# A change to a kernel

A Trainium2 kernel in raw Bass. Each change is traced through the code before it is run; then its result is given, and at the end why.

## The inputs

From the reference program:

~~~python
kernel_name = 'mk_adj_ffn_d2_adj_r2_b73b27'
~~~

The reference program's inputs, by name, type and shape:

~~~text
x: float32 [512, 128]
adj: int32 [512, 512]
L0_gnn_h_neigh: float32 [512, 128]
L0_gnn_Wq: float32 [128, 128]
L0_gnn_bq: float32 [128]
L0_gnn_Wk: float32 [128, 128]
L0_gnn_bk: float32 [128]
L0_gnn_Wv: float32 [128, 128]
L0_gnn_bv: float32 [128]
L0_gnn_Wo: float32 [128, 128]
L0_gnn_bo: float32 [128]
L0_gnn_E: float32 [2, 128]
L0_ffn_W1: float32 [128, 512]
L0_ffn_b1: float32 [512]
L0_ffn_Wg: float32 [512, 8]
L0_ffn_bg: float32 [8]
L0_ffn_Wd: float32 [8, 512, 128]
L0_ffn_bd: float32 [8, 128]
L1_gnn_Wq: float32 [128, 128]
L1_gnn_Wk: float32 [128, 128]
L1_ffn_Wg: float32 [128, 8]
L1_ffn_bg: float32 [8]
L1_ffn_W1: float32 [8, 128, 512]
L1_ffn_b1: float32 [8, 512]
L1_ffn_W2: float32 [8, 512, 128]
L1_ffn_b2: float32 [8, 128]
~~~

## The kernel

This version passes the check below. Parts that the changes do not touch are left out, as marked.

~~~python
from contextlib import ExitStack
import concourse.bass as bass
from concourse import mybir
F32 = mybir.dt.float32
F32R = mybir.dt.float32r
BF16 = mybir.dt.bfloat16
I32 = mybir.dt.int32
U32 = mybir.dt.uint32
ALU = mybir.AluOpType
ACT = mybir.ActivationFunctionType
AX = mybir.AxisListType.X
P = 128
N = 512
T = N // P
D = 128
H = 8
# ... lines 17 to 19 left out
HID = 512
KT = HID // P
E = 8
EH = E // 2
LN_EPS = 1e-5
COS_EPS = 1e-4
# ... lines 26 to 28 left out
BLOCK = 32
# ... lines 30 to 43 left out
N_ROWS = _place(ROWS, [("bv", 2 * P), ("bo", D), ("bg0", E), ("bg1", E), ("iota", E)])
N_CHUNKS = 2 * KT + 2 * E
# ... lines 46 to 52 stand in the diff
PROJ = {"k0": 2, "k1": 3, "q0": 5, "k": 6, "q": 7}
PROJ_NO = {name: i for i, name in enumerate(PROJ)}
V_BANKS = [2, 3]
MT_BANKS = [4, 5, 7, 3]
# ... lines 57 to 63 stand in the diff
        def sem(name):
            return ctx.enter_context(nc.semaphore(name))
        ps = ctx.enter_context(nc.psum_tensor("ps", [P, 8, 512], F32))
        x_sb = sb("x_sb", [P, T, D])
# ... lines 68 to 74 stand in the diff
        w_lo = sb("w_lo", [P, SLOTS, 512], F32R)
        mask = sb("mask", [P, T, N], BF16)
        maskT = sb("maskT", [P, T, N], BF16)
        identb = sb("identb", [P, P], BF16)
        sel = sb("sel", [P, E, P], F32R)
# ... lines 80 to 83 left out
        big = sb("big", [P, 16, 512])
        h_hi = sb("h_hi", [P, KT, 512], F32R)
        h_lo = sb("h_lo", [P, KT, 512], F32R)
        xbo = sb("xbo", [P, T, D])
        x1 = sb("x1", [P, T, D])
        x2 = sb("x2", [P, T, D])
        x3 = sb("x3", [P, T, D])
        xf = sb("xf", [P, T, D])
        f_sb = sb("f_sb", [P, T, D + 2])
        xn = sb("xn", [P, T, D])
        xT = sb("xT", [P, N])
        xT_hi = sb("xT_hi", [P, N], F32R)
        xT_lo = sb("xT_lo", [P, N], F32R)
        attn = sb("attn", [P, T, D])
# ... lines 98 to 103 stand in the diff
        base = sb("base", [P, N_POWERS])
        root = sb("root", [P, N_POWERS])
# ... lines 106 to 109 left out
        rec = sb("rec", [P, 2 * H])
        logit = sb("logit", [P, T, E])
        top = sb("top", [P, T, E])
        topi = sb("topi", [P, T, E], U32)
        topf = sb("topf", [P, T, E])
# ... lines 115 to 121 stand in the diff
        ss = sb("ss", [P, T, 2])
# ... lines 123 to 130 stand in the diff
        proj_hi = h_hi[:, 0:2, :]
# ... lines 132 to 138 stand in the diff
            a, b = EARLY[name]
            w = (b - a) // n
            return early_sb[:, a + i * w:a + (i + 1) * w]
        def l_(name, i=0, n=1):
            a, b = LATE[name]
            w = (b - a) // n
            return late_sb[:, a + i * w:a + (i + 1) * w]
        def early_cols(first, last):
            return slice(EARLY[first][0], EARLY[last][1])
        def r_(name):
            return rows_sb[:, ROWS[name][0]:ROWS[name][1]]
        def tok(t):
            return slice(t * P, (t + 1) * P)
        ident = e_("ident")
        names = """ld_x ld_base ld_all ld_keys ld_wv ld_late ld_rows ld_bias st_out
            mask_made msg_made identb_made sel_made ln1 ln2 ln4 fr
# ... lines 155 to 170 stand in the diff
            old = c - SLOTS
            if old < 0:
                return
            if old < WD_CHUNKS:
                eng.wait_ge(S["gm2"], 2 * T)
            elif (old - WD_CHUNKS) % 2 == 0:
                eng.wait_ge(S["h_mm"], KT * ((old - WD_CHUNKS) // 2 + 1))
            else:
                eng.wait_ge(S["y_mm"], (old - WD_CHUNKS) // 2 + 1)
        @block.sync
        def _(sp):
            sp.dma_start(x_sb[:, :, :], x.rearrange("(t p) d -> p t d", p=P)).then_inc(S["ld_x"], 16)
            c = early_cols("e1", "wk0")
            sp.dma_start(early_sb[:, c], early[:, c]).then_inc(S["ld_keys"], 16)
            c = early_cols("ident", "wq0")
            sp.dma_start(early_sb[:, c], early[:, c]).then_inc(S["ld_base"], 16)
            c = early_cols("wk", "fb1")
            sp.dma_start(early_sb[:, c], early[:, c]).then_inc(S["ld_all"], 16)
# ... lines 189 to 191 left out
            sp.dma_start(early_sb[:, c], early[:, c]).then_inc(S["ld_wv"], 16)
            for t in range(1, T):
                sp.dma_start(adj_sb[:, t, :], adj_t[t]).then_inc(ld_adj[t], 16)
            def stack(dst, src, p):
                sp.dma_start(dst.bitcast(F32), src.bitcast(F32)).then_inc(stacked[p], 16)
            for p in range(1, PAIRS):
                for part_, blocks in ((proj_hi, (0, 2)), (proj_lo, (1,))):
                    sp.wait_ge(S["pr_hi" if part_ is proj_hi else "pr_lo"], PROJ_NO["k"] + 1)
                    sp.wait_ge(S["zeroed_k"], 1)
# ... lines 201 to 206 left out
                sp.wait_ge(S["pr_hi"], PROJ_NO["q"] + 1)
                for b in range(2):
                    stack(q_st[b * BLOCK:(b + 1) * BLOCK, p, :], proj_hi[src, 1, :], p)
# ... lines 210 to 216 stand in the diff
                    sp.wait_ge(S["split"], c - STAGES + 1)
                sp.dma_start(stage[:, c % STAGES, :], chunks[c]).then_inc(ld_stage[c % STAGES], 16)
        @block.gpsimd
        def _(pool):
            nc.gpsimd.memset(minus_half[:, :], -0.5)
            nc.gpsimd.memset(one_row[:, :], 1.0)
            nc.gpsimd.memset(k_st[0:3 * BLOCK, 2:H, :].bitcast(F32), 0.0).then_inc(S["zeroed_k"], 1)
# ... lines 224 to 227 left out
            nc.gpsimd.memset(wT_st[:, :].bitcast(F32), 0.0).then_inc(S["zeroed"], 1)
            def power(name):
                a, b = POWER[name]
                pool.wait_ge(S["power_in"], POWER_NO[name] + 1)
                nc.gpsimd.tensor_tensor(root[:, a:b], base[:, a:b], minus_half[:, 0:b - a], ALU.pow)\
                    .then_inc(S["power_out"], 1)
            def split(c):
                pool.wait_ge(ld_stage[c % STAGES], 16 * (c // STAGES + 1))
                chunk_free(pool, c)
                raw, hi, lo = stage[:, c % STAGES, :], w_hi[:, c % SLOTS, :], w_lo[:, c % SLOTS, :]
# ... lines 238 to 247 stand in the diff
            def add_part(e):
# ... lines 249 to 254 stand in the diff
                if c == 0:
                    pool.wait_ge(S["ld_late"], 16)
                    wg = l_("wg0").rearrange("p (k e) -> p k e", k=KT)
                    nc.gpsimd.tensor_scalar(wg_st[:, :, 0:E], wg, 1.0, 0.0, ALU.mult, ALU.add)\
                        .then_inc(S["wg_hi"], 1)
# ... lines 260 to 283 stand in the diff
                split(c)
            for e in range(2, E - 1):
                add_part(e)
        @block.scalar
        def _(act):
            act.dma_start(rows_sb[:, :], rows.partition_broadcast(P)).then_inc(S["ld_rows"], 16)
            act.wait_ge(S["zeroed"], 1)
            nc.scalar.activation(warm[:, :], minus_half[:, 0:1], ACT.Exp).then_inc(S["warmed"], 1)
            def key_ones(heads):
                b = slice(3 * BLOCK, 4 * BLOCK)
                col = slice(3 * BLOCK + heads.start, 3 * BLOCK + heads.stop)
                nc.scalar.copy(k_st[b, heads, :], ident[b, col].unsqueeze(2)
                               .to_broadcast([BLOCK, heads.stop - heads.start, N])).then_inc(S["ones_made"], 1)
# ... lines 297 to 315 left out
            for h in range(H):
# ... lines 317 to 326 left out
                if h == 4:
                    nc.scalar.copy(o_sb[:, :], ps[:, 7, :]).then_inc(S["o_copied"], 1)
            act.wait_ge(S["warmed"], 1)
            nc.scalar.activation(warm[:, :], warm[:, :], ACT.Gelu).then_inc(S["warmed"], 1)
            act.wait_ge(S["pv1"], 4)
            act.wait_ge(S["o_tr"], 1)
            for i in range(2):
                nc.scalar.copy(o_sb[:, half_cols(i)], ps[:, 7, half_cols(i)]).then_inc(S["o_copied"], 1)
            for i in range(2):
                act.wait_ge(S["at_tr"], i + 1)
                nc.scalar.copy(xT[:, half_cols(i)], ps[:, 2 + i, 0:2 * P]).then_inc(S["at_copied"], 1)
            for i in range(2):
                act.wait_ge(S["xT2_tr"], i + 1)
                nc.scalar.copy(xT[:, half_cols(i)], ps[:, i, 0:2 * P]).then_inc(S["xT2"], 1)
            for c in range(KT):
                act.wait_ge(S["h0_mm"], c + 1)
                nc.scalar.activation(hf[:, c, :], ps[:, 3 + c, :], ACT.Gelu,
                                     bias=e_("hb1", c, KT)).then_inc(S["h0_act"], 1)
            act.wait_ge(S["lg0_mm"], 1)
# ... lines 346 to 376 stand in the diff
                    act.wait_ge(S["h_mm"], i + 1)
                    if i >= KT:
                        act.wait_ge(S["h_lo_s"], i - KT + 1)
                    nc.scalar.activation(hf[:, c, :], ps[:, (c + 1) % 4, :], ACT.Gelu,
                                         bias=e_("fb1", i, E * KT)).then_inc(S["h_act"], 1)
            def broadcast_copy(e):
# ... lines 383 to 388 stand in the diff
            hidden(2)
            broadcast_copy(0)
# ... lines 391 to 395 left out
            for t in range(T):
                act.wait_ge(S["out_made"], t + 1)
                act.dma_start(out[tok(t), :], x3[:, t, :]).then_inc(S["st_out"], 16)
            act.wait_ge(S["st_out"], 16 * T)
        @block.vector
        def _(dve):
            steps = {"n": 0, "stats": 0}
            def then(ins):
                steps["n"] += 1
                ins.then_inc(S["chain_v"], 1)
                dve.wait_ge(S["chain_v"], steps["n"])
            def power(name):
                dve.wait_ge(S["power_out"], POWER_NO[name] + 1)
                return root[:, POWER[name][0]:POWER[name][1]]
            def statistics(src, tiles):
                for t in tiles:
                    last = nc.vector.bn_stats(out=stats[:, t, :], in_=src[:, t, :])
                last.then_inc(S["stat_made"], len(tiles))
                steps["stats"] += len(tiles)
            def variances(tiles, name):
                dve.wait_ge(S["stat_made"], steps["stats"])
                for t in tiles:
                    last = nc.vector.bn_aggr(out=mv[:, t, :], in_=stats[:, t, :])
                then(last)
                a, b = POWER[name]
                nc.vector.tensor_scalar(base[:, a:b], mv[:, tiles[0]:tiles[-1] + 1, 1], LN_EPS, None, ALU.add)\
                    .then_inc(S["power_in"], 1)
            def scaled(src, dst, tiles, name, done):
                rstd = power(name)
# ... lines 425 to 431 stand in the diff
            dve.wait_ge(S["ld_x"], 16)
            statistics(x_sb, range(T))
            variances(range(T), "ln1")
            dve.wait_ge(S["ld_keys"], 16)
            nc.vector.tensor_scalar(msgT[:, :], e_("hnT"), e_("e1"), None, ALU.add).then_inc(S["msg_made"], 1)
# ... lines 437 to 447 left out
            def row_max(p, i):
# ... lines 449 to 451 left out
                nc.vector.tensor_tensor_reduce(out=ps[:, n % 2, :], in0=ps[:, n % 2, :], in1=mask[:, t, :],
                                               scale=1.0, scalar=-3e38, op0=ALU.add, op1=ALU.max,
# ... lines 454 to 503 left out
            nc.vector.tensor_tensor(xbo[:, :, :], x_sb[:, :, :], r_("bo").unsqueeze(1).to_broadcast([P, T, D]),
                                    ALU.add)
# ... lines 506 to 511 stand in the diff
            for half in range(2):
                normalise(1, half, half)
            for i in range(2):
                dve.wait_ge(S["op_mm"], i + 1)
                nc.vector.tensor_tensor(x1[:, 2 * i:2 * i + 2, :], ps[:, 4 + i, 0:2 * P].rearrange(
                    "p (t d) -> p t d", t=2), xbo[:, 2 * i:2 * i + 2, :], ALU.add).then_inc(S["x1_made"], 1)
# ... lines 518 to 522 left out
            nc.vector.tensor_copy(den[:, 0:1], rec[:, 0:1]).then_inc(S["lone_made"], 1)
            for c in range(KT):
                dve.wait_ge(S["h0_act"], c + 1)
                nc.vector.tensor_copy(h_hi[:, c, :], hf[:, c, :]).then_inc(S["h0_hi"], 1)
                dve.wait_ge(S["h0_hi"], c + 1)
                nc.vector.tensor_tensor(h_lo[:, c, :], hf[:, c, :], h_hi[:, c, :], ALU.subtract)\
                    .then_inc(S["h0_lo"], 1)
            def logits_top(x_, bias, x_lo=None):
                then(nc.vector.tensor_tensor(logit[:, :, :], x_, bias.unsqueeze(1).to_broadcast([P, T, E]), ALU.add))
                if x_lo is not None:
                    then(nc.vector.tensor_tensor(logit[:, :, :], logit[:, :, :], x_lo, ALU.add))
                for t in range(T):
                    last = nc.vector.max(out=top[:, t, :], in_=logit[:, t, :])
                then(last)
# ... lines 537 to 541 left out
            dve.wait_ge(S["lg0_tr"], 1)
            lg = ps[:, 6, 0:2 * T * E].rearrange("p (t e) -> p t e", t=T)
            logits_top(lg[:, :, 0:E], r_("bg0"), lg[:, :, E:2 * E])
            nc.vector.tensor_tensor(prob[:, :, :], logit[:, :, :], top[:, :, 0:1].to_broadcast([P, T, E]),
                                    ALU.subtract).then_inc(S["lg0_shift"], 1)
# ... lines 547 to 549 left out
            then(nc.vector.reciprocal(prec[:, :], psum_[:, :]))
            for t in range(T):
                last = nc.vector.tensor_scalar(gate[:, t, 0:E], r_("iota"), topf[:, t, 0:1], prec[:, t:t + 1],
# ... lines 553 to 596 stand in the diff
                    dve.wait_ge(S["h_act"], i + 1)
                    if e >= 1:
                        dve.wait_ge(S["y_mm"], e)
                    nc.vector.tensor_copy(h_hi[:, c, :], hf[:, c, :]).then_inc(S["h_hi_s"], 1)
                    dve.wait_ge(S["h_hi_s"], i + 1)
# ... lines 602 to 609 stand in the diff
                dve.wait_ge(S["lg1_tanh"], 1)
                nc.vector.tensor_scalar(w01[:, :, 0], psum_[:, :], -0.5, 0.5, ALU.mult, ALU.add)
                then(nc.vector.tensor_scalar(w01[:, :, 1], psum_[:, :], 0.5, 0.5, ALU.mult, ALU.add))
                for t in range(T):
                    last = nc.vector.tensor_scalar(oh[:, t, :], r_("iota"), topf[:, t, 1:2], w01[:, t, 1:2],
                                                   ALU.is_equal, ALU.mult)
                    nc.vector.tensor_scalar(prob[:, t, :], r_("iota"), topf[:, t, 0:1], w01[:, t, 0:1],
                                            ALU.is_equal, ALU.mult)
                then(nc.vector.tensor_copy(den[:, 0:1], rec[:, 0:1]))
                for b in (0, BLOCK):
# ... lines 620 to 629 stand in the diff
                if e >= 3:
                    dve.wait_ge(S["acc_made"], e - 1)
                dst = acc[:, :] if e == 0 else part[:, e % 2, :]
                ins = nc.vector.tensor_tensor(dst, ps[:, 4 + e % 2, :], wb[:, e, :], ALU.mult)
                ins.then_inc(S["part_made"], 1)
                if e == 0:
                    dve.wait_ge(S["part_made"], 1)
                    nc.vector.tensor_copy(den[:, 0:1], rec[:, 0:1]).then_inc(S["acc_made"], 1)
# ... lines 638 to 652 left out
        def _(pe):
            def mm(out_, lhsT, rhs, start=True, stop=True):
# ... lines 655 to 661 stand in the diff
                pe.wait_ge(S["ld_rows"], 16)
                pe.wait_ge(S["zeroed"], 1)
# ... lines 664 to 805 left out
            def three_terms(out_, a_hi, a_lo, b_hi, b_lo, start, stop):
                mm(out_, a_hi, b_hi, start=start, stop=False)
# ... lines 808 to 845 stand in the diff
                    mm(ps[0:2 * E, 7, :], wg_st[:, k, :], h_hi[:, k, :], k == 0, False)
                    last = mm(ps[0:2 * E, 7, :], wg_st[:, k, :], h_lo[:, k, :], False, k == KT - 1)
                last.then_inc(S["lg0_mm"], 1)
            def logits_back(_):
                pe.wait_ge(S["lg0_copied"], 1)
                for t in range(T):
# ... lines 852 to 895 stand in the diff
                return (WD_CHUNKS + 2 * e + 1) % SLOTS
# ... lines 897 to 909 stand in the diff
                    pe.wait_ge(S["part_made"], e - 1)
                s = w2_slot(e)
                for c in range(KT):
                    pe.wait_ge(S["h_lo_s"], e * KT + c + 1)
                    last = three_terms(ps[:, 4 + e % 2, :], w_hi[:, s, tok(c)], w_lo[:, s, tok(c)], h_hi[:, c, :],
                                       h_lo[:, c, :], c == 0, c == KT - 1)
                last.then_inc(S["y_mm"], 1)
            def broadcast_weights(e):
# ... lines 918 to 933 stand in the diff
            pe.wait_ge(S["sel_made"], 1)
            broadcast_weights(0)
            broadcast_weights(1)
            expert_out(1)
            for e in range(3, E + 1):
                if e < E:
                    hidden(e)
                broadcast_weights(e - 1)
# ... lines 942 to 948 stand in the diff
            pe.wait_ge(S["part_made"], E)
            for t in range(T):
                last = mm(ps[:, 6, tok(t)], part[:, (E - 1) % 2, tok(t)], ident, False, t == T - 1)
            last.then_inc(S["fin_mm"], 1)
def _layout(inputs):
# ... lines 954 to 972 left out
    sel = np.zeros((P, E, P), f)
    for e in range(E):
        sel[e, e] = sel[BLOCK + e, e] = 1.0
    early = {
# ... lines 977 to 991 left out
    late = {
# ... lines 993 to 999 left out
    rows = {
# ... lines 1001 to 1006 left out
    return {
        "x": g["x"],
        "adj": g["adj"],
# ... lines 1010 to 1016 stand in the diff
    import numpy as np
# ... lines 1018 to 1029 left out
~~~

## The check

Each version is built for the chip and then run in the instruction-level simulator with its race detector on. The run must end, and the outputs must be finite and agree with the reference within bounds. A version can fail by a data race, a semaphore race, a deadlock, NaN or inf, wrong values, a read of memory that it has not written, or a refusal by the build. The simulator fills memory that was never written with NaN and refuses most reads of bytes that still belong to an earlier tile.

## Change 1, to the kernel above

~~~diff
--- before.py
+++ after.py
@@ -46,7 +46,8 @@
 WD_CHUNKS = 2 * KT
 SLOTS = 12
 STAGES = 4
-POWERS = [("ln1", T), ("ln2a", 2), ("ln2b", 2), ("f0", 1), ("f1", 1), ("f2", 1), ("f3", 1), ("ln4", T)]
+POWERS = [("ln1", T), ("ln2a", 2), ("ln2b", 2), ("f0", 1), ("f1", 1), ("f2", 1), ("f3", 1),
+          ("ln4a", 2), ("ln4b", 2)]
 POWER = {}
 N_POWERS = _place(POWER, POWERS)
 POWER_NO = {name: i for i, (name, _) in enumerate(POWERS)}
@@ -57,7 +58,8 @@
 A_LEAD = 3
 STACK_DMAS = 9
 WARM0 = 10
-def build(nc, x, adj, early, late, rows, biases, chunks, out):
+EARLY_SPLITS = 5
+def build(nc, x, adj, early, late, rows, bd, b2, chunks, out):
     with ExitStack() as ctx:
         def sb(name, shape, dt=F32):
             return ctx.enter_context(nc.sbuf_tensor(name, shape, dt))
@@ -68,7 +70,8 @@
         early_sb = sb("early_sb", [P, N_EARLY])
         late_sb = sb("late_sb", [P, N_LATE])
         rows_sb = sb("rows_sb", [P, N_ROWS])
-        bias_sb = sb("bias_sb", [E, 2 * D])
+        b2_sb = sb("b2_sb", [E, D])
+        bd_st = sb("bd_st", [P, E * D], F32R)
         stage = sb("stage", [P, STAGES, 512])
         adj_sb = stage[:, :, :].bitcast(I32)
         w_hi = sb("w_hi", [P, SLOTS, 512], F32R)
@@ -98,6 +101,8 @@
         o_sb = sb("o_sb", [P, N])
         acc = o_sb
         part = sb("part", [P, 2, N])
+        bd_sb = part[0:2 * BLOCK, :, :].rearrange("p a b -> p (a b)")
+        idle = sb("idle", [P, P], BF16)
         squares = sb("squares", [P, 2 * T, D], BF16)
         stats = sb("stats", [P, T, 6])
         mv = sb("mv", [P, T, 2])
@@ -115,7 +120,6 @@
         prob = sb("prob", [P, T, E])
         psum_ = sb("psum_", [P, T])
         gate = sb("gate", [P, T, 64])
-        gateT = sb("gateT", [E, N])
         wT_st = sb("wT_st", [P, N], F32R)
         w01 = sb("w01", [P, T, 2])
         oh = sb("oh", [P, T, E])
@@ -123,8 +127,10 @@
         rs = sb("rs", [P, T, 2])
         prec = sb("prec", [P, T])
         warm = sb("warm", [P, 1])
+        wg1_st = sb("wg1_st", [P, 2 * E], F32R)
         wg_st = sb("wg_st", [P, KT, 2 * E], F32R)
         lgT = sb("lgT", [2 * E, N])
+        gateT = lgT[0:E, :]
         one_row = sb("one_row", [1, P])
         lone = sb("lone", [P, T])
         diag = xbo
@@ -132,7 +138,7 @@
         proj_lo = h_lo[:, 0:2, :]
         hf = big[:, 0:KT, :]
         prob2 = big[:, 0:T, :]
-        kqn = big[:, 4:6, :].rearrange("p a (b c) -> p (a b) c", c=2 * D)
+        kqn = big[:, 4, :].rearrange("p (b c) -> p b c", c=D)
         kqT = big[:, 6:8, :]
         wb = big[:, 8:16, :]
         def e_(name, i=0, n=1):
@@ -155,16 +161,17 @@
             pr_mm pr_hi pr_lo v_mm v_made xT1_tr xT1 mt_tr mt_made
             sa rowmax negm_made nm_tr nm_in sb_mm exp1 pv1 o_copied o_tr o_normed
             at_tr at_copied op_mm x1_made xT2_tr xT2 h0_mm h0_act h0_hi h0_lo lg0_mm lg0_shift lg0_exp gate0
-            g0_tr g0_copied bd_mm gm2 combined xbd_made
-            lone_made diag_made f_tr f_copied kq_mm kq_ss kq_max kq_root kq_normed kq_tr kq_copied at2_mm exp2 pv2 x3_made
+            gm2 combined xc_made
+            lone_made diag_made f_tr f_copied kq_mm q_copied kq_ss kq_max kq_root kq_normed kq_tr kq_copied at2_mm exp2 pv2 x3_made
             xT4_tr xT4_hi xT4_lo xT4 h_mm h_act h_hi_s h_lo_s y_mm lg1_mm lg1_d lg1_tanh gate1
             w_tr w_st wb_mm wb_made part_made acc_made fin_mm out_made
-            power_in power_out split wd_free w1_free w2_free chain_v chain_g pool_chain zeroed zeroed_k zeroed_w ones_made wg_hi wg_made lg0_copied lg0_tr warmed stat_made""".split()
+            power_in power_out split wd_free w1_free w2_free chain_v chain_g pool_chain zeroed zeroed_k zeroed_w ones_made wg_hi wg_made wg1_hi wg1_made bd_hi bd_made ld_bd lg1_copied lg1_tr fs_made lg0_copied lg0_tr warmed stat_made""".split()
         S = {n: sem(n) for n in names}
         ld_adj = [sem(f"ld_adj{t}") for t in range(T)]
         stacked = [sem(f"stacked{p}") for p in range(PAIRS)]
         ld_stage = [sem(f"ld_stage{i}") for i in range(STAGES)]
         block = ctx.enter_context(nc.Block())
+        old, new = slice(0, (T - 1) * P), slice((T - 1) * P, N)
         def half_cols(i):
             return slice(2 * i * P, 2 * (i + 1) * P)
         def chunk_free(eng, c):
@@ -210,7 +217,8 @@
                 sp.wait_ge(S["pr_lo"], PROJ_NO["q"] + 1)
                 stack(q_st[2 * BLOCK:3 * BLOCK, p, :], proj_lo[src, 1, :], p)
             sp.dma_start(late_sb[:, :], late).then_inc(S["ld_late"], 16)
-            sp.dma_start(bias_sb[:, :], biases).then_inc(S["ld_bias"], 16)
+            sp.dma_start(bd_sb, bd.partition_broadcast(2 * BLOCK)).then_inc(S["ld_bd"], 16)
+            sp.dma_start(b2_sb[:, :], b2).then_inc(S["ld_bias"], 16)
             sp.wait_ge(S["mask_made"], T)
             for c in range(N_CHUNKS):
                 if c >= STAGES:
@@ -238,10 +246,7 @@
                 nc.gpsimd.tensor_scalar(hi, raw, 1.0, 0.0, ALU.mult, ALU.add).then_inc(S["pool_chain"], 1)
                 pool.wait_ge(S["pool_chain"], c + 1)
                 nc.gpsimd.tensor_tensor(lo, raw, hi, ALU.subtract).then_inc(S["split"], 1)
-            pool.wait_ge(S["zeroed"], 1)
             def norms(t):
-                pool.wait_ge(S["kq_ss"], t + 1)
-                nc.gpsimd.tensor_scalar(rs[:, t, :], ss[:, t, :], COS_EPS ** 2, None, ALU.max).then_inc(S["kq_max"], 1)
                 pool.wait_ge(S["kq_max"], t + 1)
                 nc.gpsimd.tensor_tensor(rs[:, t, :], rs[:, t, :], minus_half[:, 0:2], ALU.pow)\
                     .then_inc(S["kq_root"], 1)
@@ -249,6 +254,7 @@
                 pool.wait_ge(S["part_made"], e + 1)
                 pool.wait_ge(S["acc_made"], e)
                 nc.gpsimd.tensor_tensor(acc[:, :], acc[:, :], part[:, e % 2, :], ALU.add).then_inc(S["acc_made"], 1)
+            pool.wait_ge(S["zeroed"], 1)
             power("ln1")
             for c in range(SLOTS):
                 split(c)
@@ -260,24 +266,25 @@
                     pool.wait_ge(S["wg_hi"], 1)
                     nc.gpsimd.tensor_tensor(wg_st[:, :, E:2 * E], wg, wg_st[:, :, 0:E], ALU.subtract)\
                         .then_inc(S["wg_made"], 1)
+                    nc.gpsimd.tensor_scalar(wg1_st[:, 0:E], l_("wg1"), 1.0, 0.0, ALU.mult, ALU.add)\
+                        .then_inc(S["wg1_hi"], 1)
+                    pool.wait_ge(S["wg1_hi"], 1)
+                    nc.gpsimd.tensor_tensor(wg1_st[:, E:2 * E], l_("wg1"), wg1_st[:, 0:E], ALU.subtract)\
+                        .then_inc(S["wg1_made"], 1)
             power("ln2a")
             power("ln2b")
             pool.wait_ge(S["lone_made"], 1)
             for t in range(T):
                 last = nc.gpsimd.tensor_tensor(diag[:, t, :], ident, lone[:, t:t + 1].to_broadcast([P, P]), ALU.mult)
             last.then_inc(S["diag_made"], 1)
-            power("f0")
-            power("f1")
-            norms(0)
-            power("f2")
-            norms(1)
-            power("f3")
-            norms(2)
-            norms(3)
-            for c in range(SLOTS, SLOTS + 4):
+            for t in range(T):
+                power(f"f{t}")
+                norms(t)
+            for c in range(SLOTS, SLOTS + EARLY_SPLITS):
                 split(c)
-            power("ln4")
-            for c in range(SLOTS + 4, N_CHUNKS - 2):
+            power("ln4a")
+            power("ln4b")
+            for c in range(SLOTS + EARLY_SPLITS, N_CHUNKS - 2):
                 split(c)
             add_part(1)
             for c in range(N_CHUNKS - 2, N_CHUNKS):
@@ -346,31 +353,45 @@
             nc.scalar.copy(lgT[:, :], ps[0:2 * E, 7, :]).then_inc(S["lg0_copied"], 1)
             act.wait_ge(S["lg0_shift"], 1)
             nc.scalar.activation(prob[:, :, :], prob[:, :, :], ACT.Exp).then_inc(S["lg0_exp"], 1)
-            for t in range(T):
+            def features_copy(t):
                 act.wait_ge(S["f_tr"], t + 1)
-                nc.scalar.copy(xT[:, tok(t)], ps[:, 4, 0:P]).then_inc(S["f_copied"], 1)
+                nc.scalar.copy(xT[:, tok(t)], ps[:, 7, 0:P]).then_inc(S["f_copied"], 1)
+            def lengths(t):
                 act.wait_ge(S["kq_mm"], t + 1)
                 for i in range(2):
                     last = nc.scalar.activation(squares[:, 2 * t + i, :], ps[:, 5, i * D:(i + 1) * D], ACT.Square,
                                                 accum_out=ss[:, t, i:i + 1])
                 last.then_inc(S["kq_ss"], 1)
+                nc.scalar.copy(kqT[:, 1, tok(t)], ps[:, 5, 2 * D:3 * D]).then_inc(S["q_copied"], 1)
+            def keys_normed(t):
                 act.wait_ge(S["kq_root"], t + 1)
-                for i in range(2):
-                    last = nc.scalar.activation(kqn[:, t, i * D:(i + 1) * D], ps[:, 5, i * D:(i + 1) * D], ACT.Copy,
-                                                scale=rs[:, t, i:i + 1])
-                last.then_inc(S["kq_normed"], 1)
+                nc.scalar.activation(kqn[:, t, :], ps[:, 5, 0:D], ACT.Copy, scale=rs[:, t, 0:1])\
+                    .then_inc(S["kq_normed"], 1)
                 act.wait_ge(S["kq_tr"], t + 1)
-                nc.scalar.copy(kqT[:, :, tok(t)], ps[:, 6, 0:2 * P].rearrange("p (a b) -> p a b", a=2))\
-                    .then_inc(S["kq_copied"], 1)
-            for j in range(T):
-                act.wait_ge(S["at2_mm"], j + 1)
-                nc.scalar.activation(prob2[:, j, :], ps[:, j, :], ACT.Exp).then_inc(S["exp2"], 1)
+                nc.scalar.copy(kqT[:, 0, tok(t)], ps[:, 6, 0:P]).then_inc(S["kq_copied"], 1)
+            def attend(i, j, bank, cols):
+                act.wait_ge(S["at2_mm"], i + 1)
+                nc.scalar.activation(prob2[:, j, cols], ps[:, bank, cols], ACT.Exp, scale=rs[:, j, 1:2])\
+                    .then_inc(S["exp2"], 1)
+            for t in range(T - 1):
+                features_copy(t)
+                lengths(t)
+                keys_normed(t)
+            t = T - 1
+            attend(0, 0, 2, old)
+            features_copy(t)
+            attend(1, 1, 3, old)
+            lengths(t)
+            attend(2, 2, 4, old)
+            keys_normed(t)
+            attend(3, t, 7, slice(0, N))
+            for j in range(t):
+                attend(4 + j, j, 2 + j, new)
             act.wait_ge(S["warmed"], 2)
             nc.scalar.activation(warm[:, :], warm[:, :], ACT.Gelu).then_inc(S["warmed"], 1)
-            act.wait_ge(S["xT4_tr"], 1)
-            nc.scalar.copy(xT_hi[:, :], ps[:, 0, :]).then_inc(S["xT4_hi"], 1)
-            act.wait_ge(S["xT4_lo"], 1)
-            nc.scalar.copy(xT[:, :], ps[:, 0, :]).then_inc(S["xT4"], 1)
+            for i in range(2):
+                act.wait_ge(S["xT4_tr"], i + 1)
+                nc.scalar.copy(xT_hi[:, half_cols(i)], ps[:, 4 + i, 0:2 * P]).then_inc(S["xT4_hi"], 1)
             def hidden(e):
                 for c in range(KT):
                     i = e * KT + c
@@ -383,6 +404,8 @@
                 act.wait_ge(S["wb_mm"], e + 1)
                 nc.scalar.copy(wb[:, e, :], ps[:, 6 + e % 2, :]).then_inc(S["wb_made"], 1)
             hidden(0)
+            act.wait_ge(S["lg1_mm"], 1)
+            nc.scalar.copy(lgT[:, :], ps[0:2 * E, 6, :]).then_inc(S["lg1_copied"], 1)
             act.wait_ge(S["lg1_d"], 1)
             nc.scalar.activation(psum_[:, :], psum_[:, :], ACT.Tanh, scale=0.5).then_inc(S["lg1_tanh"], 1)
             hidden(1)
@@ -425,7 +448,8 @@
                 for i, t in enumerate(tiles):
                     nc.vector.tensor_scalar(dst[:, t, 0:D], src[:, t, :], mv[:, t, 0:1], rstd[:, i:i + 1],
                                             ALU.subtract, ALU.mult).then_inc(done, 1)
-            nc.vector.memset(squares[:, 0, :], 0.0).then_inc(S["zeroed_w"], 1)
+            nc.vector.memset(idle[:, :], 0.0).then_inc(S["zeroed_w"], 1)
+            nc.vector.memset(bd_st[2 * BLOCK:P, :].bitcast(F32), 0.0).then_inc(S["zeroed_w"], 1)
             def normalise_rows(src, dst, tiles, name, done):
                 variances(tiles, name)
                 scaled(src, dst, tiles, name, done)
@@ -506,6 +530,11 @@
             dve.wait_ge(S["ld_late"], 16)
             nc.vector.tensor_copy(sel[:, :, :], l_("sel").rearrange("p (e m) -> p e m", e=E))\
                 .then_inc(S["sel_made"], 1)
+            both, low = slice(0, 2 * BLOCK), slice(BLOCK, 2 * BLOCK)
+            dve.wait_ge(S["ld_bd"], 16)
+            then(nc.vector.tensor_copy(bd_st[both, :], bd_sb))
+            nc.vector.tensor_tensor(bd_st[low, :], bd_sb[low, :], bd_st[low, :], ALU.subtract)\
+                .then_inc(S["bd_made"], 1)
             nc.vector.tensor_scalar(lone[:, :], mx[:, :, 0], LEAST_MAX, None, ALU.is_lt)
             for half in range(2):
                 normalise(0, half, 7)
@@ -553,44 +582,59 @@
                                                ALU.is_equal, ALU.mult)
             last.then_inc(S["gate0"], 1)
             dve.wait_ge(S["gate0"], 1)
-            dve.wait_ge(S["g0_tr"], 1)
-            nc.vector.tensor_copy(gateT[:, :], ps[0:E, 6, :]).then_inc(S["g0_copied"], 1)
-            dve.wait_ge(S["bd_mm"], 1)
-            nc.vector.tensor_tensor(x1[:, :, :], x1[:, :, :], ps[:, 7, :].rearrange("p (t d) -> p t d", t=T),
-                                    ALU.add).then_inc(S["xbd_made"], 1)
-            dve.wait_ge(S["xbd_made"], 1)
-            def combine(t):
-                for half in range(2):
-                    dve.wait_ge(S["gm2"], 2 * t + half + 1)
-                    for e in range(half * EH, (half + 1) * EH):
-                        ins = nc.vector.scalar_tensor_tensor(
-                            out=x2[:, t, :], in0=ps[:, 2 * (t % 2) + half, (e % EH) * D:(e % EH + 1) * D],
-                            scalar=gate[:, t, e:e + 1], in1=(x1 if e == 0 else x2)[:, t, :],
-                            op0=ALU.mult, op1=ALU.add)
-                        if e < E - 1:
-                            then(ins)
-                ins.then_inc(S["combined"], 1)
-                dve.wait_ge(S["combined"], t + 1)
+            def combine(t, half):
+                dve.wait_ge(S["gm2"], 2 * t + half + 1)
+                for e in range(half * EH, (half + 1) * EH):
+                    ins = nc.vector.scalar_tensor_tensor(
+                        out=x2[:, t, :], in0=ps[:, 2 * ((t + 1) % 2) + half, (e % EH) * D:(e % EH + 1) * D],
+                        scalar=gate[:, t, e:e + 1], in1=(x1 if e == 0 else x2)[:, t, :],
+                        op0=ALU.mult, op1=ALU.add)
+                    if e < E - 1:
+                        then(ins)
+                if half:
+                    ins.then_inc(S["combined"], 1)
+                    dve.wait_ge(S["combined"], t + 1)
+            def bound(t):
+                dve.wait_ge(S["kq_ss"], t + 1)
+                a = POWER[f"f{t}"][0]
+                nc.vector.scalar_tensor_tensor(out=rs[:, t, :], in0=base[:, a:a + 1].to_broadcast([P, 2]),
+                                               scalar=COS_EPS ** 2, in1=ss[:, t, :], op0=ALU.mult, op1=ALU.max)\
+                    .then_inc(S["kq_max"], 1)
             for t in range(T):
-                combine(t)
+                combine(t, 0)
+                if t:
+                    scaled(x2, f_sb, [t - 1], f"f{t - 1}", S["fr"])
+                    bound(t - 1)
+                combine(t, 1)
                 statistics(x2, [t])
-                normalise_rows(x2, f_sb, [t], f"f{t}", S["fr"])
+                variances([t], f"f{t}")
+                nc.vector.tensor_scalar(xn[:, t, :], x2[:, t, :], mv[:, t, 0:1], None, ALU.subtract)\
+                    .then_inc(S["xc_made"], 1)
+            scaled(x2, f_sb, [T - 1], f"f{T - 1}", S["fr"])
+            bound(T - 1)
             dve.wait_ge(S["fr"], T)
-            then(nc.vector.scalar_tensor_tensor(out=xf[:, :, :], in0=f_sb[:, :, 0:D], scalar=0.5, in1=x2[:, :, :],
-                                                op0=ALU.mult, op1=ALU.add))
-            dve.wait_ge(S["pv2"], T)
-            then(nc.vector.reciprocal(rec[:, 0:T], ps[:, 4:8, D]))
-            for t in range(T + 1):
-                if t < T:
-                    nc.vector.scalar_tensor_tensor(out=x3[:, t, :], in0=ps[:, 4 + t, 0:D], scalar=rec[:, t:t + 1],
+            nc.vector.scalar_tensor_tensor(out=xf[:, :, :], in0=f_sb[:, :, 0:D], scalar=0.5, in1=x2[:, :, :],
+                                           op0=ALU.mult, op1=ALU.add).then_inc(S["fs_made"], 1)
+            dve.wait_ge(S["fs_made"], 1)
+            for i in range(2):
+                dve.wait_ge(S["pv2"], i + 1)
+                a = ps[:, i, 0:2 * (D + 2)].rearrange("p (t d) -> p t d", t=2)
+                tiles = [2 * i, 2 * i + 1]
+                then(nc.vector.reciprocal(rec[:, 2 * i:2 * i + 2], a[:, :, D]))
+                for k, t in enumerate(tiles):
+                    nc.vector.scalar_tensor_tensor(out=x3[:, t, :], in0=a[:, k, 0:D], scalar=rec[:, t:t + 1],
                                                    in1=xf[:, t, :], op0=ALU.mult, op1=ALU.add)\
                         .then_inc(S["x3_made"], 1)
-                if t >= 1:
-                    dve.wait_ge(S["x3_made"], t)
-                    statistics(x3, [t - 1])
-            normalise_rows(x3, xn, range(T), "ln4", S["ln4"])
-            dve.wait_ge(S["xT4_hi"], 1)
-            nc.vector.tensor_tensor(xT_lo[:, :], ps[:, 0, :], xT_hi[:, :], ALU.subtract).then_inc(S["xT4_lo"], 1)
+                for t in tiles:
+                    dve.wait_ge(S["x3_made"], t + 1)
+                    statistics(x3, [t])
+                variances(tiles, "ln4a" if i == 0 else "ln4b")
+            scaled(x3, xn, [0, 1], "ln4a", S["ln4"])
+            scaled(x3, xn, [2, 3], "ln4b", S["ln4"])
+            for i in range(2):
+                dve.wait_ge(S["xT4_hi"], i + 1)
+                nc.vector.tensor_tensor(xT_lo[:, half_cols(i)], ps[:, 4 + i, 0:2 * P], xT_hi[:, half_cols(i)],
+                                        ALU.subtract).then_inc(S["xT4_lo"], 1)
             def split_hidden(e):
                 for c in range(KT):
                     i = e * KT + c
@@ -602,8 +646,9 @@
                     nc.vector.tensor_tensor(h_lo[:, c, :], hf[:, c, :], h_hi[:, c, :], ALU.subtract)\
                         .then_inc(S["h_lo_s"], 1)
             def routing():
-                dve.wait_ge(S["lg1_mm"], 1)
-                logits_top(ps[:, 6, 0:T * E].rearrange("p (t e) -> p t e", t=T), r_("bg1"))
+                dve.wait_ge(S["lg1_tr"], 1)
+                lg = ps[:, 7, 0:2 * T * E].rearrange("p (t e) -> p t e", t=T)
+                logits_top(lg[:, :, 0:E], r_("bg1"), lg[:, :, E:2 * E])
                 nc.vector.tensor_tensor(psum_[:, :], top[:, :, 1], top[:, :, 0], ALU.subtract)\
                     .then_inc(S["lg1_d"], 1)
                 top_numbers()
@@ -620,10 +665,10 @@
                     last = nc.vector.tensor_tensor(gate[:, :, b:b + E], prob[:, :, :], oh[:, :, :], ALU.add)
                 last.then_inc(S["gate1"], 1)
                 dve.wait_ge(S["w_tr"], 1)
-                then(nc.vector.tensor_copy(wT_st[0:64, :], ps[0:64, 7, :]))
-                nc.vector.tensor_copy(gateT[:, :], ps[0:E, 7, :])
+                then(nc.vector.tensor_copy(wT_st[0:64, :], ps[0:64, 6, :]))
+                nc.vector.tensor_copy(gateT[:, :], ps[0:E, 6, :])
                 b = slice(BLOCK, 2 * BLOCK)
-                nc.vector.tensor_tensor(wT_st[b, :], ps[b, 7, :], wT_st[b, :], ALU.subtract).then_inc(S["w_st"], 1)
+                nc.vector.tensor_tensor(wT_st[b, :], ps[b, 6, :], wT_st[b, :], ALU.subtract).then_inc(S["w_st"], 1)
             def weigh(e):
                 dve.wait_ge(S["y_mm"], e + 1)
                 dve.wait_ge(S["wb_made"], e + 1)
@@ -655,7 +700,7 @@
                 return nc.tensor.matmul(out_, lhsT, rhs, start=start, stop=stop, skip_group_check=True)
             def keep_warm(count, bank):
                 for _ in range(count):
-                    mm(ps[:, bank, :], squares[:, 0, :], squares[:, 0, :].unsqueeze(1).to_broadcast([P, 4, P]))
+                    mm(ps[:, bank, :], idle[:, :], idle[:, :].unsqueeze(1).to_broadcast([P, 4, P]))
             def project(name, w, src):
                 mm(ps[:, PROJ[name], :], w, src).then_inc(S["pr_mm"], 1)
             def values(i):
@@ -808,38 +853,59 @@
                 mm(out_, a_hi, b_lo, start=False, stop=False)
                 return mm(out_, a_lo, b_hi, start=False, stop=stop)
             def experts_tile(t, after):
+                bank = 2 * ((t + 1) % 2)
                 if t >= 2:
                     pe.wait_ge(S["combined"], t - 1)
                 for half in range(2):
+                    mm(ps[:, bank + half, :], sel[:, 0, :], bd_st[:, half * EH * D:(half + 1) * EH * D], True, False)
                     for k in range(KT):
                         c = 2 * k + half
-                        if t == 0:
-                            pe.wait_ge(S["h0_lo"], k + 1)
-                            pe.wait_ge(S["split"], c + 1)
-                        last = three_terms(ps[:, 2 * (t % 2) + half, :], h_hi[:, k, tok(t)], h_lo[:, k, tok(t)],
-                                           w_hi[:, c, :], w_lo[:, c, :], k == 0, k == KT - 1)
+                        last = three_terms(ps[:, bank + half, :], h_hi[:, k, tok(t)], h_lo[:, k, tok(t)],
+                                           w_hi[:, c, :], w_lo[:, c, :], False, k == KT - 1)
                         if k == KT - 1:
                             last.then_inc(S["gm2"], 1)
                         for at, step, tile in after:
                             if at == half * KT + k:
                                 step(tile)
+            def first_tile():
+                pe.wait_ge(S["split"], WD_CHUNKS)
+                pe.wait_ge(S["sel_made"], 1)
+                pe.wait_ge(S["bd_made"], 1)
+                for half in range(2):
+                    mm(ps[:, 2 + half, :], sel[:, 0, :], bd_st[:, half * EH * D:(half + 1) * EH * D], True, False)
+                def low(k):
+                    pe.wait_ge(S["h0_lo"], k + 1)
+                    for half in range(2):
+                        last = mm(ps[:, 2 + half, :], h_lo[:, k, tok(0)], w_hi[:, 2 * k + half, :], False, k == KT - 1)
+                        if k == KT - 1:
+                            last.then_inc(S["gm2"], 1)
+                for k in range(KT):
+                    pe.wait_ge(S["h0_hi"], k + 1)
+                    for half in range(2):
+                        for w in (w_hi, w_lo):
+                            mm(ps[:, 2 + half, :], h_hi[:, k, tok(0)], w[:, 2 * k + half, :], False, False)
+                    if k:
+                        low(k - 1)
+                low(KT - 1)
             def features_back(t):
-                pe.wait_ge(S["fr"], t + 1)
-                if t:
+                pe.wait_ge(S["xc_made"], t + 1)
+                if t == 0:
+                    pe.wait_ge(S["lg0_copied"], 1)
+                else:
                     pe.wait_ge(S["f_copied"], t)
-                nc.tensor.transpose(ps[:, 4, 0:P], f_sb[:, t, 0:D], ident).then_inc(S["f_tr"], 1)
+                nc.tensor.transpose(ps[:, 7, 0:P], xn[:, t, :], ident).then_inc(S["f_tr"], 1)
             def keys_queries(t):
                 pe.wait_ge(S["f_copied"], t + 1)
                 if t:
                     pe.wait_ge(S["kq_normed"], t)
-                mm(ps[:, 5, 0:2 * D], xT[:, tok(t)], l_("wkq")).then_inc(S["kq_mm"], 1)
-            def keys_queries_back(t):
+                    pe.wait_ge(S["q_copied"], t)
+                mm(ps[:, 5, 0:2 * D], xT[:, tok(t)], l_("wkq"))
+                mm(ps[:, 5, 2 * D:3 * D], l_("wkq")[:, D:2 * D], xT[:, tok(t)]).then_inc(S["kq_mm"], 1)
+            def keys_back(t):
                 pe.wait_ge(S["kq_normed"], t + 1)
                 if t:
                     pe.wait_ge(S["kq_copied"], t)
-                for i in range(2):
-                    last = nc.tensor.transpose(ps[:, 6, i * P:(i + 1) * P], kqn[:, t, i * D:(i + 1) * D], ident)
-                last.then_inc(S["kq_tr"], 1)
+                nc.tensor.transpose(ps[:, 6, 0:P], kqn[:, t, :], ident).then_inc(S["kq_tr"], 1)
             def logits(_):
                 pe.wait_ge(S["wg_made"], 1)
                 for k in range(KT):
@@ -852,44 +918,63 @@
                     last = nc.tensor.transpose(ps[:, 6, t * 2 * E:(t + 1) * 2 * E], lgT[:, tok(t)],
                                                ident[0:2 * E, 0:2 * E])
                 last.then_inc(S["lg0_tr"], 1)
-            def gates_back(_):
-                pe.wait_ge(S["gate0"], 1)
-                for t in range(T):
-                    last = nc.tensor.transpose(ps[0:E, 6, tok(t)], gate[:, t, 0:E], ident)
-                last.then_inc(S["g0_tr"], 1)
-            def gated_bias(_):
-                pe.wait_ge(S["g0_copied"], 1)
-                pe.wait_ge(S["ld_bias"], 16)
-                for t in range(T):
-                    last = mm(ps[:, 7, tok(t)], gateT[:, tok(t)], bias_sb[:, 0:D])
-                last.then_inc(S["bd_mm"], 1)
-            experts_tile(0, [(3, logits, 0), (5, logits_back, 0)])
-            experts_tile(1, [(1, gates_back, 0), (2, gated_bias, 0)])
-            experts_tile(2, [(0, features_back, 0), (2, keys_queries, 0), (6, keys_queries_back, 0)])
-            experts_tile(3, [(0, features_back, 1), (2, keys_queries, 1), (6, keys_queries_back, 1)])
-            for t in range(2, T):
-                features_back(t)
-                keys_queries(t)
-                keys_queries_back(t)
+            def attention(j, bank, cols):
+                mm(ps[:, bank, cols], identb[:, :], maskT[:, j, cols], stop=False)
+                mm(ps[:, bank, cols], kqT[:, 1, tok(j)], kqT[:, 0, cols], start=False).then_inc(S["at2_mm"], 1)
+            def pv_out(t):
+                return ps[:, t // 2, (t % 2) * (D + 2):(t % 2 + 1) * (D + 2)]
+            def own_features(t):
+                mm(pv_out(t), diag[:, t, :], f_sb[:, t, :], t % 2 == 0, False)
+            def propagate(t, j):
+                return mm(pv_out(t), prob2[:, j, tok(t)], f_sb[:, j, :], False, t % 2 == 1 and j == T - 1)
+            first_tile()
+            logits(0)
+            experts_tile(1, [(1, logits_back, 0)])
+            experts_tile(2, [(5, features_back, 0), (6, keys_queries, 0)])
+            experts_tile(3, [(0, keys_back, 0), (1, features_back, 1), (2, keys_queries, 1), (4, keys_back, 1),
+                             (5, features_back, 2), (6, keys_queries, 2)])
+            last_tile = T - 1
+            keys_back(2)
+            pe.wait_ge(S["kq_copied"], last_tile)
+            attention(0, 2, old)
+            features_back(last_tile)
+            attention(1, 3, old)
+            attention(2, 4, old)
+            keys_queries(last_tile)
             pe.wait_ge(S["combined"], T)
+            pe.wait_ge(S["diag_made"], 1)
+            pe.wait_ge(S["fr"], last_tile)
+            for t in (0, 1):
+                own_features(t)
+            for j in range(last_tile):
+                pe.wait_ge(S["exp2"], j + 1)
+                for t in (0, 1):
+                    propagate(t, j)
+                if j == 0:
+                    own_features(2)
+                    pe.wait_ge(S["fr"], T)
+                    own_features(3)
+                propagate(2, j)
+            keys_back(last_tile)
             pe.wait_ge(S["kq_copied"], T)
-            for j in range(T):
-                mm(ps[:, j, :], identb[:, :], maskT[:, j, :], stop=False)
-                mm(ps[:, j, :], kqT[:, 1, tok(j)], kqT[:, 0, :], start=False).then_inc(S["at2_mm"], 1)
-            pe.wait_ge(S["diag_made"], 1)
-            pe.wait_ge(S["xbd_made"], 1)
-            for t in range(T):
-                mm(ps[:, 4 + t, 0:D + 2], diag[:, t, :], f_sb[:, t, :], True, False)
-            for j in range(T):
-                pe.wait_ge(S["exp2"], j + 1)
-                for t in range(T):
-                    last = mm(ps[:, 4 + t, 0:D + 2], prob2[:, j, tok(t)], f_sb[:, j, :], False, j == T - 1)
-                    if j == T - 1:
-                        last.then_inc(S["pv2"], 1)
-            for t in range(T):
-                pe.wait_ge(S["ln4"], t + 1)
-                last = nc.tensor.transpose(ps[:, 0, tok(t)], xn[:, t, :], ident)
-            last.then_inc(S["xT4_tr"], 1)
+            attention(last_tile, 7, slice(0, N))
+            for j in range(last_tile):
+                attention(j, 2 + j, new)
+            pe.wait_ge(S["exp2"], T)
+            for t in range(last_tile):
+                last = propagate(t, last_tile)
+                if t == 1:
+                    last.then_inc(S["pv2"], 1)
+            last = propagate(last_tile, last_tile)
+            for j in range(last_tile):
+                pe.wait_ge(S["exp2"], T + j + 1)
+                last = mm(pv_out(last_tile), prob2[:, j, new], f_sb[:, j, :], False, j == last_tile - 1)
+            last.then_inc(S["pv2"], 1)
+            for i in range(2):
+                for t in (2 * i, 2 * i + 1):
+                    pe.wait_ge(S["ln4"], t + 1)
+                    last = nc.tensor.transpose(ps[:, 4 + i, (t % 2) * P:(t % 2 + 1) * P], xn[:, t, :], ident)
+                last.then_inc(S["xT4_tr"], 1)
             def w1_slot(e):
                 return (WD_CHUNKS + 2 * e) % SLOTS
             def w2_slot(e):
@@ -897,13 +982,17 @@
             def hidden(e):
                 pe.wait_ge(S["split"], WD_CHUNKS + 2 * e + 1)
                 s = w1_slot(e)
-                for c in range(KT):
-                    if e:
-                        pe.wait_ge(S["h_act"], (e - 1) * KT + c + 1)
-                    elif c == KT - 1:
-                        pe.wait_ge(S["xT4"], 1)
-                    three_terms(ps[:, (c + 1) % 4, :], w_hi[:, s, tok(c)], w_lo[:, s, tok(c)], xT_hi[:, :],
-                                xT_lo[:, :], True, True).then_inc(S["h_mm"], 1)
+                for i in range(2 if e == 0 else 1):
+                    cols = half_cols(i) if e == 0 else slice(0, N)
+                    for c in range(KT):
+                        if e:
+                            pe.wait_ge(S["h_act"], (e - 1) * KT + c + 1)
+                        elif c == 0:
+                            pe.wait_ge(S["xT4_lo"], i + 1)
+                        last = three_terms(ps[:, (c + 1) % 4, cols], w_hi[:, s, tok(c)], w_lo[:, s, tok(c)],
+                                           xT_hi[:, cols], xT_lo[:, cols], True, True)
+                        if e or i:
+                            last.then_inc(S["h_mm"], 1)
             def expert_out(e):
                 pe.wait_ge(S["split"], WD_CHUNKS + 2 * e + 2)
                 if e >= 2:
@@ -918,16 +1007,19 @@
                 if e >= 2:
                     pe.wait_ge(S["wb_made"], e - 1)
                 mm(ps[:, 6 + e % 2, :], sel[:, e, :], wT_st[:, :]).then_inc(S["wb_mm"], 1)
-            pe.wait_ge(S["xT4_lo"], 1)
             hidden(0)
+            pe.wait_ge(S["wg1_made"], 1)
+            mm(ps[0:2 * E, 6, :], wg1_st[:, :], xT_hi[:, :], True, False)
+            mm(ps[0:2 * E, 6, :], wg1_st[:, :], xT_lo[:, :], False, True).then_inc(S["lg1_mm"], 1)
+            hidden(1)
+            pe.wait_ge(S["lg1_copied"], 1)
             for t in range(T):
-                last = mm(ps[:, 6, t * E:(t + 1) * E], xT[:, tok(t)], l_("wg1"))
-            last.then_inc(S["lg1_mm"], 1)
-            hidden(1)
+                last = nc.tensor.transpose(ps[:, 7, t * 2 * E:(t + 1) * 2 * E], lgT[:, tok(t)], ident[0:2 * E, 0:2 * E])
+            last.then_inc(S["lg1_tr"], 1)
             expert_out(0)
             pe.wait_ge(S["gate1"], 1)
             for t in range(T):
-                last = nc.tensor.transpose(ps[0:64, 7, tok(t)], gate[:, t, :], ident)
+                last = nc.tensor.transpose(ps[0:64, 6, tok(t)], gate[:, t, :], ident)
             last.then_inc(S["w_tr"], 1)
             hidden(2)
             pe.wait_ge(S["w_st"], 1)
@@ -942,7 +1034,7 @@
                 expert_out(e - 1)
             pe.wait_ge(S["wb_made"], E)
             for t in range(T):
-                mm(ps[:, 6, tok(t)], gateT[:, tok(t)], bias_sb[:, D:2 * D], t == 0, False)
+                mm(ps[:, 6, tok(t)], gateT[:, tok(t)], b2_sb[:, :], t == 0, False)
             pe.wait_ge(S["acc_made"], E - 1)
             for t in range(T):
                 mm(ps[:, 6, tok(t)], acc[:, tok(t)], ident, False, False)
@@ -1010,7 +1102,8 @@
         "early": np.concatenate([early[k] for k in EARLY], axis=1),
         "late": np.concatenate([late[k] for k in LATE], axis=1),
         "rows": np.concatenate([rows[k] for k in ROWS]),
-        "biases": np.concatenate([g["L0_ffn_bd"], g["L1_ffn_b2"]], axis=1),
+        "bd": g["L0_ffn_bd"].reshape(-1),
+        "b2": g["L1_ffn_b2"],
         "chunks": np.concatenate([wd, w12], axis=0),
     }
 def kernel(**inputs):
~~~

### Trace

1. Hunks in order.
- `POWERS` splits ln4 into `ln4a`/`ln4b`.
- `build` takes `bd` and `b2`. New tiles are `b2_sb`, `bd_st`, `idle` and `wg1_st`; `bd_sb` aliases `part`, `gateT` aliases `lgT[0:E]`, and `kqn` shrinks to `big[:, 4]`.
- Semaphores are renamed, and `old`/`new` column slices appear.
- SP loads `bd` broadcast to 64 partitions, and `b2`.
- Pool drops its max, makes `wg1_st`, and reorders powers and splits.
- ACT splits the attention exps over banks 2, 3, 4, 7 and folds `rs[:, j, 1:2]` into them.
- DVE memsets `idle` and `bd_st`, builds `bd_st`, combines in halves, centres `xn`, and reads PV from banks 0 and 1.
- PE adds `first_tile` on banks 2 and 3, moves features to bank 7, splits attention, and puts xT4 in banks 4 and 5.
- lg1 goes through banks 6 and 7.
- The host packing changes.

2. `bd_st` values. Is every row written before PE reads it? Rows 64..127 come from the DVE memset, rows 0..63 from `tensor_copy(bd_st[both, :], bd_sb)` after `ld_bd` 16. Rows 32..63 become raw minus hi, after a `then`. `sel[:, 0, :]` is one in rows 0 and 32, so the matmul yields hi+lo of the bias on all tokens. Half 0 takes columns 0:512 (experts 0..3), half 1 takes 512:1024. The gate then multiplies (expert + bd), equal to the removed gated bias. `bd_made` gates PE, which closes it.

3. `zeroed_w` now receives two increments, both from DVE. Its wait is among lines left out. The `idle` memset is first, so a wait for 1 still covers `idle`.

4. Bound algebra. With k = W·xc, the normalised length squared is ss/base. `max(base*COS_EPS**2, ss)` to the power -0.5 gives the same unit vector. `base` for f_t is read after `scaled` has waited on `power_out`. The query factor moves into the exp row scale `rs[:, j, 1:2]`, and row j is the query tile's partition. It also multiplies the mask, whose constant is left out; a very large negative stays suppressed.

5. Cyclic wait in tiles 1..3? DVE t=1: combine half 0 (gm2 3), then `bound(0)` wants kq_ss 1. PE tile 2 needs combined 1, already given; it issues features_back(0) at 5 and keys_queries(0) at 6, then ACT gives kq_ss 1. DVE finishes t=1 (combined 2), releasing tile 3. There keys_back(0) needs root 1 and keys_queries(1) gives kq_ss 2, which `bound(1)` awaits at t=2. features_back(2) at 5 needs xc_made 3, available once t=2 ends. keys_queries(2) at 6 gives kq_ss 3 for `bound(2)`, while gm2 7 was already posted. Pool alternates power f_t and norms(t) in that order. No cycle.

6. Last tile. PE: attention 0, features_back(3), attention 1 and 2, keys_queries(3), exp2 1..3, keys_back(3). ACT: attend 0, copy, attend 1, lengths, attend 2, keys_normed(3). Each ACT item has its producer earlier on PE. attention(3) raises at2_mm to 4, the new-column ones to 7, matching `attend(4 + j, ...)`.

7. Late bank reuse. Banks 2 and 3 are rewritten by attention 0 and 1 after kq_copied 3, which follows xc_made 3 and thus combine(2). The `new` columns in banks 2..4 follow exp2 3. Bank 7 follows f_copied 4. Banks 0 and 1 for PV follow combined 4. `own_features(0)` starts bank 0; tile 1 overwrites because, as the Trainium skill's PSUM page says, a write without first_mm overwrites where the bit is clear. Bank 1 likewise with tiles 2 and 3. xT4 banks 4 and 5 follow exp2 7 and kq_copied 4.

8. `hidden(0)` in two halves. The second half's start clears the bank's bits but leaves the first half's data, already complete. h_mm comes only at i=1, four increments. `gateT` over `lgT` is written after w_tr, which follows the lg1_tr transposes on PE. Bank 6 passes from logits to gates via gate1, bank 7 to wb via w_st. These close.

9. Early bank reuse. Who last uses banks 2 and 3 before `first_tile`? ACT line `activation(hf[:, c, :], ps[:, 3 + c, :], ACT.Gelu, ...)` with c = 0 reads bank 3 entire and then raises h0_act to 1. The old tile 0 used banks 0 and 1 and waited `h0_lo` k+1 before any matmul.

10. The new code waits `split` 8, `sel_made` 1, `bd_made` 1, then issues `mm(ps[:, 2 + half, :], sel[:, 0, :], ...)` for half = 0, 1. At half = 1 this is a start write over all of bank 3. Only later comes `pe.wait_ge(S["h0_hi"], k + 1)`. Does any of the three waits imply h0_act 1? `split` 8 comes from Pool's first loop, which depends on ln1, the loads and `ld_late`. `sel_made` and `bd_made` are raised on DVE before `normalise(0, half, 7)`, long before h0. None follows the GELU.

11. Could PE's own order help? The h0 matmuls are in left-out lines. They must precede the GELU, and h0_mm orders the GELU after the matmul, not the later bias write after the GELU. PE might be several matmuls past c = 0, but elapsed time is no ordering. The former code needed no h0_act wait there, since its own h0_lo wait covered every bank. The hidden lines could hold one; no printed line does.

12. Bank 2's earlier reader, the at_copied copy, lies before xT2 on ACT; h0 needs xT2, so bank 2 is safe. Bank 3's other old reader, at_copied i=1, is likewise safe. Only the c = 0 GELU of bank 3 remains open.

13. Space: `bd_st` 4096, `idle` 256, `wg1_st` 64, bias tile down 512, `gateT` down 2048; growth is under 2 KiB. Operand types mirror legal forms (F32R with F32R, PSUM fp32).

14. Weighing: data flow, counts and numerics trace clean. The open fault is the bias matmul writing bank 3 with nothing printed ordering it after ACT's read of h0 chunk 0. The Trainium skill's PSUM page also makes a TensorE write beside a ScalarE read of one bank an error. The forecast is a data race on PSUM bank 3, tempered by the hidden PE lines.

Verdict before the run: it fails with a data race (chance of passing: 38 in 100).

### Result

The version failed with a data race.

~~~text
PsumBankConflict: PSUM bank conflict (core 0): Activation READ(ps) and the earlier PE WRITE(ps) both use PSUM bank 3, partitions 0-31, and nothing orders them: the earlier instruction is PE instruction #237 and engine Activation is only synchronized with PE instructions through #232.
Prior Instruction I-1577 :  PE Matmult out=[dt.float32@ps_set+1536:[[4096, 128], [1, 512]]] in=[dt.float32r@bd_st_set+512:[[1024, 128], [1, 512]], dt.float32r@sel_set:[[1024, 128], [1, 128]]] start_tensor_calc=True stop_tensor_calc=False tile_size=(128, 128) tile_position=(0, 0) 
Current Instruction I-413 : ACT Activation wait:S[h0_mm]>=1 out=[dt.float32@big_set:[[8192, 128], [1, 512]]] in=[dt.float32@ps_set+1536:[[4096, 128], [1, 512]], dt.float32@early_sb_set+1286:[[1578, 128], [1, 1]], 1, 0] func=ActivationFunctionType.Gelu  update:S[h0_act]++1
~~~

## Trying a fix

Steps 10 and 14 found it: PE #237 is the half 1 bias write; I-413 is the c = 0 GELU. `first_tile` needs `h0_act` 1 first. Likewise, removing `gated_bias` removed the only printed `ld_bias` wait, although `b2_sb` is still read; restore it there.

~~~diff
--- before.py
+++ after.py
@@ -872,4 +872,5 @@
                 pe.wait_ge(S["sel_made"], 1)
                 pe.wait_ge(S["bd_made"], 1)
+                pe.wait_ge(S["h0_act"], 1)
                 for half in range(2):
                     mm(ps[:, 2 + half, :], sel[:, 0, :], bd_st[:, half * EH * D:(half + 1) * EH * D], True, False)
@@ -1034,4 +1035,5 @@
                 expert_out(e - 1)
             pe.wait_ge(S["wb_made"], E)
+            pe.wait_ge(S["ld_bias"], 16)
             for t in range(T):
                 mm(ps[:, 6, tok(t)], gateT[:, tok(t)], b2_sb[:, :], t == 0, False)
~~~

The first wait puts the bank 3 write after the GELU's read; that GELU needs only earlier PE work, so no cycle arises. The second covers the `b2_sb` DMA, issued before SP's chunk loop, with its full count of 16. No space or value changes. The remaining risk is a further race that the first conflict hid, perhaps involving left-out lines. Chance of passing: 83 in 100.

The patched version passed the check.

The pass confirms both waits together; neither was run alone, so the `ld_bias` hunk is not proven, and the patched version was not run on a chip. The `h0_act` wait cures the reported fault. It also holds back half 0, whose bank 2 the GELU does not read; by the printed lines the wait could stand before half 1. "needs only earlier PE work" is too narrow. By the message the GELU waits for `h0_mm` 1 and is synchronized with PE through #232, ahead of #237, but its bias is loaded into `early_sb` and it stands behind earlier ACT work. The run ended, so no cycle arose.

## Why change 1 failed

The rule is one of order on a PSUM bank: accesses by two engines to one bank in the same quadrant, reads and writes alike, must be ordered. Here the write by PE must follow the read by ACT. The Trainium skill's PSUM page agrees: a TensorE write beside a ScalarE read of one bank and quadrant raises `PSUM_COLLISION`, and the bias could replace h0 before it is read. A chip is exposed, though whether the timing meets is not run.

Before the change, tile 0 used banks 0 and 1 and waited for `h0_lo` before its matmuls; tile 1, in banks 2 and 3, followed `h0_lo` 4.

The trace in hindsight. The forecast was right, and by the real cause: steps 9 to 11 found it. Step 14's "data flow, counts and numerics trace clean" is false of the printed lines: the final `mm(..., b2_sb[:, :], ...)` had no printed wait on `ld_bias`, and step 1 did not list the loss. A left-out line could still hold such a wait. The patched version puts the wait back, but the message does not report this, and no run tested it alone. Step 11 rested on left-out PE lines; the message settles that they hold no wait that keeps the write behind the read. The mask constant of step 4 and the `zeroed_w` wait of step 3 also rested on left-out lines; neither figures in the message.

To carry over. When accumulation groups move to other PSUM banks and a first matmul is hoisted above the data waits, name the last access to each bank by another engine, read or write, and find a wait that orders the new write after it. When a helper that held the only printed wait on a load is deleted, look for other readers of that load.
